# A change to a kernel

A Trainium2 kernel in raw Bass. Each change is traced through the code before it is run; then its result is given, and at the end why.

## The inputs

From the reference program:

~~~python
kernel_name = 'mk_conv_attn_hybrid_d2_conv_nchw256_r4_4fe627'
~~~

The reference program's inputs, by name, type and shape:

~~~text
x: float32 [4, 64, 16, 16]
L0_conv_wq: float32 [8, 64]
L0_conv_bq: float32 [8]
L0_conv_wk: float32 [8, 64]
L0_conv_bk: float32 [8]
L0_conv_wv: float32 [8, 64]
L0_conv_bv: float32 [8]
L0_conv_wo: float32 [64, 8]
L0_conv_bo: float32 [64]
L1_attn_Wcq: float32 [64, 24]
L1_attn_q_norm_w: float32 [24]
L1_attn_Wq_nope: float32 [24, 512]
L1_attn_Wq_rope: float32 [24, 256]
L1_attn_Wckv: float32 [64, 32]
L1_attn_kv_norm_w: float32 [32]
L1_attn_Wk_nope: float32 [32, 512]
L1_attn_Wv: float32 [32, 512]
L1_attn_Wk_rope: float32 [64, 16]
L1_attn_W_imp: float32 [64, 1]
L1_attn_Wsel_k: float32 [64, 768]
L1_attn_Wsel_v: float32 [64, 512]
L1_attn_Wwin_k: float32 [64, 768]
L1_attn_Wwin_v: float32 [64, 512]
L1_attn_Wgate: float32 [64, 3]
L1_attn_Wproj: float32 [512, 64]
L1_ffn_U_i: float32 [64, 64]
L1_ffn_V_i: float32 [64, 64]
L1_ffn_b_i: float32 [64]
L1_ffn_U_f: float32 [64, 64]
L1_ffn_V_f: float32 [64, 64]
L1_ffn_b_f: float32 [64]
L1_ffn_U_c: float32 [64, 64]
L1_ffn_V_c: float32 [64, 64]
L1_ffn_b_c: float32 [64]
L1_ffn_U_o: float32 [64, 64]
L1_ffn_V_o: float32 [64, 64]
L1_ffn_b_o: float32 [64]
~~~

## The kernel

This version passes the check below. Parts that the changes do not touch are left out, as marked.

~~~python
from contextlib import ExitStack
import concourse.bass as bass
from concourse import mybir
F32 = mybir.dt.float32
BF16 = mybir.dt.bfloat16
ALU = mybir.AluOpType
ACT = mybir.ActivationFunctionType
AX = mybir.AxisListType
NB, CH, T = 4, 64, 256
INNER = 8
NH, NOPE, ROPE, VD = 16, 32, 16, 32
HD = NOPE + ROPE
RQ, RKV = 24, 32
WINDOW, KEEP = 32, 128
NP = NH // 2
TB = T // 128
MAXROW, ROPEROW = 32, 48
NGRP = NH // 4
CQ, CKV, IMP, GATE = 0, RQ, RQ + RKV, RQ + RKV + 1
NCAT = GATE + 3
QROW, ONEROW, KROW = CH, CH + RQ, CH + 32
SCALE = float(HD) ** -0.5
PLACED = {"wqa": (QROW, KROW), "wqb": (QROW, KROW), "wk1": (KROW, 128), "wwa": (0, KROW), "wwb": (0, KROW),
          "wsa": (0, KROW), "wsb": (0, KROW), "wkr": (0, KROW), "wv1": (KROW, 128), "wwv": (0, CH), "wsv": (0, CH)}
FIRST = ("pair", "ident", "wqk", "bqk", "wv2", "wo9", "bv9")
AWAKE = 3
END_AWAKE = (7, 7)
STEPS = 8
def conv_attn_lstm(nc, d, out):
    with ExitStack() as ctx:
        def sb(name, shape, dt=F32):
            return ctx.enter_context(nc.sbuf_tensor(name, shape, dt))
        def sem(name):
            return ctx.enter_context(nc.semaphore(name))
        c = {k: sb("w_" + k, [128 if k in PLACED else d[k].shape[0], *d[k].shape[1:]]) for k in d if k != "x"}
        ident, ones = c["ident"], c["ones"]
        ident16 = sb("ident16", [128, 128], BF16)
        masks16 = sb("masks16", [128, 4, 128], BF16)
        corner16 = sb("corner16", [128, 2, 32], BF16)
        krw = sb("krw", [128, 2, 128])
        u_half = sb("u_half", [CH + 1, 3, CH])
        v_half = sb("v_half", [128, 3, CH])
        xc = sb("xc", [128, 2, T])
        yc = sb("yc", [128, 2, T])
        qc, kc = sb("qc", [CH, 2, T]), sb("kc", [CH, 2, T])
        bnc = sb("bnc", [128, 2, 6])
        mvc = sb("mvc", [128, 2, 2])
        gsum = sb("gsum", [128, 4])
        grp = sb("grp", [128, 4])
# ... lines 50 to 66 left out
        rstd = sb("rstd", [128, NB * TB])
        tokT = sb("tokT", [128, NB + 1, T])
        cat = sb("cat", [128, NB * TB, NCAT])
        sq = sb("sq", [128, NB * TB, RQ + RKV])
# ... lines 71 to 80 left out
        pos = sb("pos", [128, TB, NB])
        xsT = sb("xsT", [128, NB + 1, KEEP])
        tok_b, xs_b = sb("tok_b", [128, T]), sb("xs_b", [128, KEEP])
        QT = sb("QT", [128, NP, 2, T])
        K1, KW = (sb(n, [128, NP, T]) for n in ("K1", "KW"))
        KS = sb("KS", [128, NP, KEEP])
        krp = sb("krp", [128, T])
        V1, VW = (sb(n, [128, TB, NH, VD + 1]) for n in ("V1", "VW"))
        VS = sb("VS", [128, NH, VD + 1])
# ... lines 90 to 98 left out
        oT = sb("oT", [128, NGRP, 128])
        xn2T = sb("xn2T", [CH + 1, T + STEPS, NB])
        x2T = sb("x2T", [CH, NB, T])
        y = cp[0:CH, 0:NB, :]
        hh = sb("hh", [128, 2 * STEPS, NB])
        hs = sb("hs", [CH, 2, STEPS, NB])
        half = sb("half", [CH, STEPS, NB])
        scan = sb("scan", [CH, 56])
        bank = [ctx.enter_context(nc.psum_tensor(f"bank{i}", [128, 512], F32)) for i in range(8)]
        names = """w_first w_ready x_ready dve act pe pool pool_c staged pjd_ready pjd_free pja_ready pja_free
            rp_ready rp_done sm_ready sm_free cn_ready cn_free mx_ready mt_ready mtv_done mta_done
            x2_done q_low hs_ready st_ready ex_done ec_ready ec_done pv_done o_ready o_free oc_ready ot_ready ot_done y_ready
            xs_ready h_ready g_in t_gate c_new t_cell hc_ready y_done out_done tail tail_done""".split()
        S = {n: sem(n) for n in names}
        block = ctx.enter_context(nc.Block())
        later = [k for k in c if k not in FIRST]
        nf, nw = len(FIRST), len(later)
        D = {}
        A_ = {"exp": 0, "cpt1": 9, "cpt3": 10, "gate": 11}
        E_BANK, P_BANK = (6, 7, 0, 1), (2, 3, 4, 5)
        def projections(qb):
            q, keys = slice(128 * qb, 128 * qb + 128), slice(0, 128 * qb + 128)
            w = lambda k, p, n: [c[k][:, i, :] for i in range(p, p + n)]
            units = [("rope", krp[:, keys].unsqueeze(1), [krw[:, 0, :]], [krw[:, 1, :]], tok_b[:, keys], keys)]
            n1 = 512 // keys.stop
            for p in range(0, NP, 2):
                units.append(("query", QT[:, p:p + 2, :, q], w("wqa", p, 2), w("wqb", p, 2), tok_b[:, q], q))
                units.append(("rope", KW[:, p:p + 2, q], w("wwa", p, 2), w("wwb", p, 2), tok_b[:, q], q))
                units.append(("rope", KS[:, p:p + 2, :], w("wsa", p, 2), w("wsb", p, 2), xs_b[:, :], slice(0, KEEP)))
                if p % n1 == 0:
                    units.append(("plain", K1[:, p:p + n1, keys], w("wk1", p, n1), [], tok_b[:, keys], keys))
            if qb == 1:
                k = slice(128 - WINDOW, 128)
                units.append(("rope", KW[:, :, k], w("wwa", 0, NP), w("wwb", 0, NP), tok_b[:, k], k))
            return units
        def value_units(qb):
            own = [(V1[:, kb], tok_b[:, 128 * kb:128 * kb + 128], c["wv1"]) for kb in range(qb + 1)]
            own += [(VW[:, kb], tok_b[:, 128 * kb:128 * kb + 128], c["wwv"]) for kb in range(qb + 1)]
            return own + [(VS[:, :, :], xs_b[:, :], c["wsv"])]
        UNITS, VALUES = [projections(qb) for qb in range(TB)], [value_units(qb) for qb in range(TB)]
        ND = [len(u) for u in UNITS]
        NR = [sum(k != "plain" for k, *_ in u) for u in UNITS]
        NV = [len(u) for u in VALUES]
        RING, AUX, OUT, CELL, GATES = 3, 3, 4, 6, 7
        SLOTS = T // TB // NB
        P_SLOTS, M_SLOTS = 8, 6
        E_SLOT = P_SLOTS + M_SLOTS
        MT_SLOTS, EC_SLOTS = (E_SLOT - 2, E_SLOT + 1), (E_SLOT - 1, E_SLOT + 3)
        def unit_slot(qb, n):
            return n * P_SLOTS // ND[qb]
        def max_slot(h):
            return P_SLOTS + h * M_SLOTS // NH
        def out_slot(g):
            return min(E_SLOT + 4 * g + 6, SLOTS - 1)
        def before(qb, b, per_batch):
            return b * per_batch[qb] + qb * NB * per_batch[0]
        def same(qb, b, n):
            return before(qb, b, (n, n))
        @block.sync
        def _(sp):
            xv = d["x"].rearrange("(j h) c n -> h c j n", h=2)
            for h in range(2):
                sp.dma_start(xc[64 * h:64 * h + 64, :, :], xv[h]).then_inc(S["x_ready"], 16)
            for k in FIRST:
                sp.dma_start(c[k][...], d[k][...]).then_inc(S["w_first"], 16)
            sp.wait_ge(S["y_done"], T // STEPS)
            sp.dma_start(out.rearrange("b c n -> c b n"), y[:, :, :]).then_inc(S["out_done"], 16)
            sp.wait_ge(S["out_done"], 16)
        PE = {n: i + 1 for i, n in enumerate(
            "gsum qk wvo vw energy0 energy1 energy2 energy3 ptr0 ptr1 ptr2 ptr3 pv xnT0 xnT1 cat tokT0 tokT1 "
            "gate srow pos selT".split())}
        @block.gpsimd
        def _(pool):
            made = [0]
            def const(ins):
                made[0] += 1
                ins.then_inc(S["pool_c"], 1)
                pool.wait_ge(S["pool_c"], made[0])
            for k, (r0, r1) in PLACED.items():
                t = krw if k == "wkr" else c[k]
                if r0 > 0:
                    const(nc.gpsimd.memset(t[0:r0], 0.0))
                if r1 < 128:
                    const(nc.gpsimd.memset(t[r1:128], 0.0))
            const(nc.gpsimd.memset(tok[:, :, ONEROW:KROW], 1.0))
            const(nc.gpsimd.memset(xsT[CH:128, :, :], 1.0))
            const(nc.gpsimd.memset(xn2T[CH:CH + 1, :, :], 1.0))
            const(nc.gpsimd.memset(mx[:, :, :], 0.0))
            const(nc.gpsimd.memset(QT[64:128, :, 0, :], 0.0))
            const(nc.gpsimd.memset(QT[0:64, :, 1, :], 0.0))
            const(nc.gpsimd.memset(V1[:, :, :, VD:VD + 1], 1.0))
            const(nc.gpsimd.memset(VW[:, :, :, VD:VD + 1], 1.0))
            const(nc.gpsimd.memset(VS[:, :, VD:VD + 1], 1.0))
            const(nc.gpsimd.memset(hh[:, :, :], 0.0))
            const(nc.gpsimd.memset(scan[:, :], 0.0))
            const(nc.gpsimd.memset(xn2T[0:CH, T:T + STEPS, :], 0.0))
            const(nc.gpsimd.memset(half[:, :, :], 0.5))
            nc.gpsimd.memset(hs[:, 0, :, :], 0.0).then_inc(S["hs_ready"], 1)
            nc.gpsimd.memset(hs[:, 1, :, :], 0.0).then_inc(S["hs_ready"], 1)
            const(nc.gpsimd.memset(scan[:, 1:13:3], 1.0))
            const(nc.gpsimd.memset(scan[:, 17:29:3], 1.0))
            D["const"] = made[0]
            def stage(b):
                nc.gpsimd.tensor_copy(tok_b[:, :], tokT[:, b, :]).then_inc(S["staged"], 1)
                nc.gpsimd.tensor_copy(xs_b[:, :], xsT[:, b, :]).then_inc(S["staged"], 1)
            def attention(b, qb, outputs=None):
                u = q = 0
                for n, (kind, dst, wa, _, x, at) in enumerate(UNITS[qb]):
                    if kind == "plain":
                        continue
                    cols = len(wa) * (at.stop - at.start)
                    pool.wait_ge(S["pjd_free"], before(qb, b, ND) + n + 1)
                    src = [t[:, u % 3, 0:cols].rearrange("p (g n) -> p g n", g=len(wa)) for t in (ra, rb)]
                    u += 1
                    if kind == "query":
                        q += 1
                        nc.gpsimd.tensor_tensor(dst[0:64, :, 0, :], src[0][0:64], src[1][0:64],
                                                ALU.add).then_inc(S["q_low"], 1)
                        pool.wait_ge(S["q_low"], same(qb, b, NGRP) + q)
                        nc.gpsimd.tensor_tensor(dst[64:128, :, 1, :], src[0][64:128], src[1][64:128],
                                                ALU.add).then_inc(S["rp_done"], 1)
                        pool.wait_ge(S["rp_done"], before(qb, b, NR) + u)
                    else:
                        nc.gpsimd.tensor_tensor(dst, src[0], src[1], ALU.add).then_inc(S["rp_done"], 1)
                pool.wait_ge(S["pja_ready"], before(qb, b, NV) + NV[qb])
                pool.wait_ge(S["pjd_ready"], before(qb, b, ND) + ND[qb])
                if outputs:
                    outputs(b, 0)
                stage(b + 1)
                if outputs:
                    outputs(b, 1)
                for n in range(NGRP):
                    pool.wait_ge(S["o_free"], same(qb, b, NGRP) + n + 1)
                    if n >= 2:
                        pool.wait_ge(S["ot_ready"], same(qb, b, NGRP) + n - 1)
                    part = [oprod[:, n % 2, 4 * j:4 * j + 4, :].rearrange("p h v -> p (h v)") for j in range(3)]
                    nc.gpsimd.tensor_tensor(osum[:, n % 2, 0, :], part[0], part[1], ALU.add).then_inc(S["pool"], 1)
                    pool.wait_ge(S["pool"], same(qb, b, NGRP) + n + 1)
                    nc.gpsimd.tensor_tensor(osum[:, n % 2, 1, :], osum[:, n % 2, 0, :], part[2],
                                            ALU.add).then_inc(S["oc_ready"], 1)
                    if outputs and n == 1:
                        outputs(b, 2)
            def chunk_outputs(k, u):
                pool.wait_ge(S["h_ready"], (k + u + 1) * STEPS + 1)
                nc.gpsimd.tensor_tensor(hs[:, u % 2, :, :], hh[0:CH, u % 2 * STEPS:(u % 2 + 1) * STEPS, :],
                                        half[:, :, :], ALU.mult).then_inc(S["hs_ready"], 1)
                pool.wait_ge(S["hs_ready"], k + u + 3)
                cols = bass.ds((k + u) * STEPS, STEPS)
                nc.gpsimd.tensor_tensor(y[:, :, cols], x2T[:, :, cols],
                                        hs[:, u % 2, :, :].rearrange("p t b -> p b t"),
                                        ALU.add).then_inc(S["y_done"], 1)
            pool.wait_ge(S["xs_ready"], 1)
            const(nc.gpsimd.tensor_copy(tokT[:, NB, :], tokT[:, 0, :]))
            const(nc.gpsimd.tensor_copy(xsT[:, NB, :], xsT[:, 0, :]))
            stage(0)
            with pool.Fori(0, NB) as b:
                attention(b, 0)
            pool.wait_ge(S["tail_done"], 2)
            with pool.Fori(0, NB) as b:
                attention(b, 1, lambda b, u: chunk_outputs(b * (SLOTS // STEPS), u))
                chunk_outputs(b * (SLOTS // STEPS), 3)
            pool.wait_ge(S["tail_done"], 4)
            with pool.Fori(0, T // TB // STEPS // 2) as kk:
                for u in range(2):
                    chunk_outputs(kk * 2 + T // TB // STEPS, u)
        @block.vector
        def _(dve):
            count = [0]
            def inc(ins):
                ins.then_inc(S["dve"], 1)
                count[0] += 1
                return count[0]
            def after(value):
                dve.wait_ge(S["dve"], value)
            def link(ins):
                after(inc(ins))
            v = nc.vector
            def rsqrt(y, x, n):
                i, t = rint[:, 0:n], rtmp[:, 0:n]
                link(v.tensor_scalar(i, x.bitcast(mybir.dt.int32), 1, None, ALU.logical_shift_right))
                link(v.tensor_scalar(y.bitcast(mybir.dt.int32), i, -1.0, float(0x5F3759DF), ALU.mult, ALU.add))
                for _ in range(3):
                    link(v.scalar_tensor_tensor(out=t, in0=y, scalar=-0.5, in1=y, op0=ALU.mult, op1=ALU.mult))
                    link(v.tensor_tensor(t, t, x, ALU.mult))
                    link(v.scalar_tensor_tensor(out=y, in0=t, scalar=1.5, in1=y, op0=ALU.add, op1=ALU.mult))
# ... lines 284 to 293 left out
            dve.wait_ge(S["w_first"], 16 * nf)
            inc(v.tensor_copy(ident16[:, :], ident[:, :]))
            dve.wait_ge(S["pe"], PE["gsum"])
            link(v.tensor_copy(grp[:, :], bank[0][:, 0:4]))
# ... lines 298 to 322 left out
            for e in range(4):
                dve.wait_ge(S["pe"], PE[f"energy{e}"])
                src = bank[E_BANK[e]][:, :].rearrange("p (a n) -> p a n", a=2)
                D[f"cmax{e}"] = inc(v.tensor_reduce(cmax[:, 2 * e:2 * e + 2], src, AX.X, ALU.max, negate=True))
            for e in range(2):
                dve.wait_ge(S["pe"], PE[f"ptr{2 * e}"])
# ... lines 329 to 331 left out
            dve.wait_ge(S["w_ready"], 16 * nw)
            inc(v.tensor_copy(masks16[:, :, :], c["masks"][:, :, :]))
            inc(v.tensor_copy(corner16[:, :, :], c["corner"][:, :, :]))
            inc(v.tensor_scalar(u_half[:, 1:3, :], c["u3"][:, 1:3, :], 0.5, None, ALU.mult))
            inc(v.tensor_copy(u_half[:, 0, :], c["u3"][:, 0, :]))
# ... lines 337 to 362 left out
            for e in range(2):
                dve.wait_ge(S["pe"], PE[f"xnT{e}"])
                D["xnT"] = inc(v.tensor_copy(tokT[0:CH, 2 * e:2 * e + 2, :],
                                             bank[e][0:CH, :].rearrange("p (a n) -> p a n", a=2)))
            dve.wait_ge(S["pe"], PE["cat"])
# ... lines 368 to 371 left out
            link(v.tensor_reduce(ssq[:, 1, :], sq[:, :, RQ:IMP], AX.X, ALU.add))
            inc(v.tensor_scalar(ssq[:, 0, :], ssq[:, 0, :], 1.0 / RQ, 1e-6, ALU.mult, ALU.add))
            link(v.tensor_scalar(ssq[:, 1, :], ssq[:, 1, :], 1.0 / RKV, 1e-6, ALU.mult, ALU.add))
            rsqrt(rms[:, :, :].rearrange("p k a -> p (k a)"), ssq[:, :, :].rearrange("p k a -> p (k a)"), 16)
            inc(v.tensor_tensor(tok[:, :, QROW:ONEROW], cat[:, :, CQ:CKV],
                                rms[:, 0, :].unsqueeze(2).broadcast_to([128, 8, RQ]), ALU.mult))
            D["cqn"] = inc(v.tensor_tensor(tok[:, :, KROW:128], cat[:, :, CKV:IMP],
                                           rms[:, 1, :].unsqueeze(2).broadcast_to([128, 8, RKV]), ALU.mult))
            for a in range(8):
                D["diag"] = inc(v.tensor_scalar(diag[:, a, :], ident[:, :], cat[:, a, IMP:IMP + 1], None, ALU.mult))
            for e in range(2):
                dve.wait_ge(S["pe"], PE[f"tokT{e}"])
                inc(v.tensor_scalar(tokT[CH:128, 2 * e:2 * e + 2, :],
                                    bank[3 + e][CH:128, :].rearrange("p (a n) -> p a n", a=2),
                                    c["qkn"][CH:128, 0:1], None, ALU.mult))
            dve.wait_ge(S["pe"], PE["gate"])
            link(v.tensor_copy(gsm[:, :, :], bank[7][:, 0:3 * NB].rearrange("p (b g) -> p b g", g=3)))
            link(v.tensor_reduce(gm1[:, :], gsm[:, :, :], AX.X, ALU.max))
            D["gsm"] = inc(v.tensor_tensor(gsm[:, :, :], gsm[:, :, :],
                                           gm1[:, :].unsqueeze(2).broadcast_to([128, NB, 3]), ALU.subtract))
            dve.wait_ge(S["pe"], PE["srow"])
            def row(a):
                return bank[a // 4][:, 256 * ((a // 2) % 2):256 * ((a // 2) % 2) + 256]
            for a in range(8):
                n = inc(v.scalar_tensor_tensor(out=eqs[:, a, :], in0=row(a), scalar=cat[:, a, IMP:IMP + 1],
                                               in1=c["tie"][:, a % 2, :], op0=ALU.is_equal, op1=ALU.mult))
            after(n)
# ... lines 399 to 416 left out
            dve.wait_ge(S["pe"], PE["selT"])
            dve.wait_ge(S["pool_c"], D["const"])
            v.tensor_copy(xsT[0:CH, 0:NB, :], bank[3][0:CH, :].rearrange("p (b n) -> p b n", b=NB)
                          ).then_inc(S["xs_ready"], 1)
            D["phase1"] = count[0]
            v.memset(cm[:, :], 0.0).then_inc(S["x2_done"], 1)
            def attention(b, qb, step):
                nseg = 3 + qb
                u = 0
                def rotate(n):
# ... lines 427 to 441 left out
                    C, R = (t[:, at].unsqueeze(1).broadcast_to([128, g, w]) for t in (c["cos"], c["sin"]))
# ... lines 443 to 445 left out
                def maxima(h):
                    dve.wait_ge(S["sm_ready"], same(qb, b, NH) + h + 1)
                    v.tensor_reduce(nm[:, h, 0:nseg], bank[h % RING][:, 0:128 * nseg].rearrange(
                        "p (s n) -> p s n", s=nseg), AX.X, ALU.max).then_inc(S["sm_free"], 1)
# ... lines 450 to 467 left out
                def max_rows(e):
                    dve.wait_ge(S["mt_ready"], same(qb, b, 2) + e + 1)
                    v.tensor_copy(QT[MAXROW:MAXROW + 3, 4 * e:4 * e + 4, 0, 128 * qb:128 * qb + 128],
                                  bank[AUX][MAXROW:MAXROW + 3, :].rearrange("p (g n) -> p g n", g=4)
                                  ).then_inc(S["mtv_done"], 1)
                def outputs(n):
                    dve.wait_ge(S["pv_done"], same(qb, b, NH) + 4 * n + 4)
                    O = bank[OUT + n % 2][:, 0:12 * (VD + 1)].rearrange("p (a n) -> p a n", n=VD + 1)
# ... lines 476 to 503 left out
                v.tensor_tensor(x2[:, 2 * b + qb, :], x1[:, 2 * b + qb, :], bank[AUX][:, 0:CH],
                                ALU.add).then_inc(S["x2_done"], 1)
            def tail(qb):
                dve.wait_ge(S["x2_done"], NB * (qb + 1) + 1)
                D["xn2"].append(layer_norm(xn, x2, qb, TB))
                cols = slice(128 * qb, 128 * qb + 128)
                dve.wait_ge(S["tail"], 2 * qb + 1)
                v.tensor_copy(xn2T[0:CH, cols, :].rearrange("p t b -> p b t"),
                              bank[0][0:CH, :].rearrange("p (b n) -> p b n", b=NB)).then_inc(S["tail_done"], 1)
                dve.wait_ge(S["tail"], 2 * qb + 2)
                v.tensor_copy(x2T[:, :, cols],
                              bank[1][0:CH, :].rearrange("p (b n) -> p b n", b=NB)).then_inc(S["tail_done"], 1)
            def step(t, s):
                slot = s % (2 * STEPS)
                prev = (s - 1) % (2 * STEPS)
                dve.wait_ge(S["h_ready"], t + s + 1)
                v.scalar_tensor_tensor(out=scan[:, 18:30:3], in0=hh[0:CH, prev, :], scalar=0.5,
                                       in1=bank[CELL][0:CH, 2:12:3], op0=ALU.mult,
                                       op1=ALU.mult).then_inc(S["hc_ready"], 1)
                dve.wait_ge(S["hc_ready"], t + s + 1)
                dve.wait_ge(S["t_gate"], t + s + 1)
                v.tensor_tensor_scan(bank[CELL][0:CH, 0:12], scan[:, 0:12], scan[:, 16:28], 0.0, ALU.mult,
                                     ALU.add).then_inc(S["c_new"], 1)
                dve.wait_ge(S["t_cell"], t + s + 1)
                if s % STEPS == 0:
                    dve.wait_ge(S["hs_ready"], chunk(t) + s // STEPS + 1)
                v.scalar_tensor_tensor(out=hh[0:CH, slot, :], in0=scan[:, 30:42:3], scalar=1.0,
                                       in1=bank[CELL][0:CH, 16:20], op0=ALU.add, op1=ALU.mult).then_inc(S["h_ready"], 1)
            D["attn"], D["xn2"] = [count[0]], []
            with dve.Fori(0, NB) as b:
# ... lines 534 to 536 left out
            D["attn"].append(count[0])
            dve.wait_ge(S["pool_c"], D["const"])
            v.memset(bank[CELL][0:CH, 0:12], 0.0).then_inc(S["h_ready"], 1)
            with dve.Fori(0, NB) as b:
                chunk = lambda t: b * (SLOTS // STEPS)
# ... lines 542 to 550 left out
        def _(act):
# ... lines 552 to 568 left out
            def attention(b, qb, step):
                def values(m):
                    act.wait_ge(S["pja_ready"], before(qb, b, NV) + m + 1)
                    a_.activation(VALUES[qb][m][0][:, :, 0:VD], bank[AUX][:, :].rearrange("p (h v) -> p h v", v=VD),
                                  ACT.Copy).then_inc(S["pja_free"], 1)
                def max_rows(e):
                    act.wait_ge(S["mtv_done"], same(qb, b, 2) + e + 1)
                    a_.activation(QT[64 + MAXROW:64 + MAXROW + 3, 4 * e:4 * e + 4, 1, 128 * qb:128 * qb + 128],
                                  bank[AUX][64 + MAXROW:64 + MAXROW + 3, :].rearrange("p (g n) -> p g n", g=4),
                                  ACT.Copy).then_inc(S["mta_done"], 1)
                def exponentials(h):
                    cols = 128 * (3 + qb)
                    act.wait_ge(S["st_ready"], same(qb, b, NH) + h + 1)
                    if h >= 3:
                        act.wait_ge(S["pv_done"], same(qb, b, NH) + h - 2)
                    a_.activation(et[:, h % 3, 0:cols], bank[(h + 1) % RING][:, 0:cols], ACT.Exp,
                                  scale=SCALE).then_inc(S["ex_done"], 1)
                def corner(e):
                    act.wait_ge(S["ec_ready"], b * 2 + e + 1)
                    a_.activation(etc[96:128, 8 * e:8 * e + 8, :],
                                  bank[AUX][96:128, 0:256].rearrange("p (h n) -> p h n", n=32),
                                  ACT.Exp, scale=SCALE).then_inc(S["ec_done"], 1)
                def ot_copy(g):
                    act.wait_ge(S["ot_ready"], same(qb, b, NGRP) + g + 1)
                    a_.activation(oT[:, g, :], bank[AUX][:, 0:128], ACT.Copy).then_inc(S["ot_done"], 1)
                for t in range(SLOTS):
                    if step:
                        step(b * SLOTS, t, GATES, 0)
                    if 1 <= t <= NV[qb]:
                        values(t - 1)
                    if t in MT_SLOTS:
                        max_rows(MT_SLOTS.index(t))
                    if t in EC_SLOTS and qb == 1:
                        corner(EC_SLOTS.index(t))
                    if E_SLOT <= t < E_SLOT + NH:
                        exponentials(t - E_SLOT)
                    for g in range(NGRP):
                        if out_slot(g) == t:
                            ot_copy(g)
            def step(t, s, src_bank, chunks):
                o = bank[src_bank + (s // STEPS if chunks else 0)]
                act.wait_ge(S["g_in"], t + s + 1)
                src = o[0:CH, 12 * (s % STEPS):12 * (s % STEPS) + 12]
                dst = scan[:, 2:44].rearrange("p (g x) -> p g x", g=3)[:, :, 0:12:3]
                a_.activation(dst, src.rearrange("p (g b) -> p g b", g=3), ACT.Tanh).then_inc(S["t_gate"], 1)
                act.wait_ge(S["c_new"], t + s + 1)
                a_.activation(bank[CELL][0:CH, 16:20], bank[CELL][0:CH, 2:12:3], ACT.Tanh,
                              scale=0.5).then_inc(S["t_cell"], 1)
            with act.Fori(0, NB) as b:
                attention(b, 0, None)
            with act.Fori(0, NB) as b:
                attention(b, 1, step)
            with act.Fori(0, T // TB // STEPS // 2) as kk:
                for s in range(2 * STEPS):
                    step((kk * 2 + T // TB // STEPS) * STEPS, s, 0, 1)
        @block.tensor
        def _(pe):
            mm, tr = nc.tensor.matmul, nc.tensor.transpose
            def part(out, lhsT, rhs, start):
                return mm(out, lhsT, rhs, start=start, stop=True, skip_group_check=True)
            def done(name, ins):
                ins.then_inc(S["pe"], 1)
                order.append(name)
                assert len(order) == PE[name], name
            order = []
            pe.wait_ge(S["w_first"], 16 * nf)
            pe.wait_ge(S["dve"], D["gsum"])
            done("gsum", mm(bank[0][:, 0:4], c["pair"][:, :], gsum[:, :], start=True, stop=True))
            pe.wait_ge(S["dve"], D["yc"])
            for i in range(2):
                n = mm(bank[i][0:CH, :], c["wqk"][:, i, :], yc[:, :, :].rearrange("p j n -> p (j n)"),
                       start=True, stop=True)
            done("qk", n)
            done("wvo", mm(bank[2][:, 0:CH], c["wv2"][:, :], c["wo9"][0:INNER, :], start=True, stop=True))
            pe.wait_ge(S["dve"], D["wvo"])
            for a in range(8):
                b, kb = a // 2, a % 2
                r = 64 * (b % 2)
                part(bank[3 + b % 2][:, CH * (a // 4 * 2 + kb):CH * (a // 4 * 2 + kb) + CH],
                     yc[r:r + 64, b // 2, 128 * kb:128 * kb + 128], wvo[r:r + 64, :], a % 4 == 0 and a < 4 or a == 2)
            mm(bank[6][:, 0:CH], c["bv9"][:, :], c["wo9"][:, :], start=True, stop=True)
            for a in range(4):
                n = tr(bank[5][:, 128 * a:128 * a + 128], xc[:, a // 2, 128 * (a % 2):128 * (a % 2) + 128], ident[:, :])
            done("vw", n)
            pe.wait_ge(S["dve"], D["xtok"])
            for b in range(NB):
                r, j = 32 * (b % 2), b // 2
                for i in range(TB):
                    n = part(bank[E_BANK[b]][:, 256 * i:256 * i + 256], qc[r:r + INNER, j, 128 * i:128 * i + 128],
                             kc[r:r + INNER, j, :], i == 0)
                done(f"energy{b}", n)
            for b in range(NB):
                pe.wait_ge(S["act"], 2 * b + 2)
                for i in range(4):
                    n = tr(bank[P_BANK[b]][:, 128 * i:128 * i + 128],
                           cp[:, 2 * b + i // 2, 128 * (i % 2):128 * (i % 2) + 128], ident[:, :])
                done(f"ptr{b}", n)
            pe.wait_ge(S["dve"], D["cpt2"])
            pe.wait_ge(S["act"], A_["cpt3"])
            for a in range(8):
                for kb in range(TB):
                    n = part(bank[2][:, CH * a:CH * a + CH], cpt[:, a, kb, :], vw[:, a // 2 * 2 + kb, :],
                             a == 0 and kb == 0)
            done("pv", n)
            def token_transposes(src, rows, banks, names, sem_done):
                for e in range(2):
                    for i in range(4):
                        n = tr(bank[banks[e]][0:rows, 128 * i:128 * i + 128], src[:, 4 * e + i, :], ident[:, :])
                    if sem_done is None:
                        done(names[e], n)
                    else:
                        n.then_inc(sem_done, 1)
            pe.wait_ge(S["dve"], D["xn"])
            token_transposes(xn, CH, (0, 1), ("xnT0", "xnT1"), None)
            pe.wait_ge(S["dve"], D["xnT"])
            pe.wait_ge(S["w_ready"], 16 * nw)
            for a in range(8):
                n = part(bank[2][:, NCAT * a:NCAT * a + NCAT], tokT[0:CH, a // 2, 128 * (a % 2):128 * (a % 2) + 128],
                         c["wcat"][:, :], a == 0)
            done("cat", n)
            pe.wait_ge(S["dve"], D["cqn"])
            pe.wait_ge(S["pool_c"], D["const"])
            token_transposes(tok, 128, (3, 4), ("tokT0", "tokT1"), None)
            for t in range(TB):
                n = mm(bank[7][:, 0:3 * NB], ones[:, :], cat[:, t:8:2, GATE:GATE + 3], start=t == 0, stop=t == 1)
            done("gate", n)
            pe.wait_ge(S["dve"], D["diag"])
            for a in range(8):
                n = part(bank[a // 4][:, 128 * (a % 4):128 * (a % 4) + 128], ones[:, :], diag[:, a, :], a % 4 == 0)
            done("srow", n)
            pe.wait_ge(S["dve"], D["sel"])
            part(bank[2][:, 0:NB], c["lt"][:, :], sel[:, :, 0], True)
            part(bank[2][:, NB:2 * NB], c["lt"][:, :], sel[:, :, 1], False)
            done("pos", part(bank[2][:, NB:2 * NB], ones[:, :], sel[:, :, 0], False))
            pe.wait_ge(S["dve"], D["psel"])
            for a in range(8):
                n = part(bank[3][0:CH, KEEP * (a // 2):KEEP * (a // 2) + KEEP], xn[:, a, :], diag[:, a, :], a == 0)
            done("selT", n)
            def keep_awake(n, o):
                for _ in range(n):
                    mm(o[:, :], ident16[:, :], masks16[:, :, :].rearrange("p a n -> p (a n)"), start=True, stop=True)
            def attention(b, qb, step):
                q, nk = slice(128 * qb, 128 * qb + 128), 128 * (qb + 1)
                def project(n):
                    kind, _, wa, wb, x, at = UNITS[qb][n]
                    o, w = bank[n % RING], at.stop - at.start
                    if n >= RING:
                        pe.wait_ge(S["pjd_free"], before(qb, b, ND) + n - RING + 1)
                    for i in range(len(wa)):
                        last = part(o[:, w * i:w * i + w], wa[i], x, i == 0)
                    for i in range(len(wb)):
                        last = part(o[:, T + w * i:T + w * i + w], wb[i], x, False)
                    last.then_inc(S["pjd_ready"], 1)
                def values_in(m):
                    if m == 0:
                        pe.wait_ge(S["x2_done"], same(qb, b, 1) + 1)
                    else:
                        pe.wait_ge(S["pja_free"], before(qb, b, NV) + m)
                    _, x, w = VALUES[qb][m]
                    mm(bank[AUX][:, :], x, w[:, :], start=True, stop=True).then_inc(S["pja_ready"], 1)
                def scores(h):
                    Q, p, o = QT[:, h // 2, h % 2, q], h // 2, bank[h % RING]
                    if h % 4 == 0:
                        pe.wait_ge(S["rp_done"], before(qb, b, NR) + 1 + 3 * (h // 4 + 1))
                    if h < RING:
                        pe.wait_ge(S["pjd_free"], before(qb, b, ND) + ND[qb] - RING + 1 + h)
                    else:
                        pe.wait_ge(S["sm_free"], same(qb, b, NH) + h - RING + 1)
                    part(o[:, 0:nk], Q, K1[:, p, 0:nk], True)
                    part(o[:, nk:nk + 128], Q, KS[:, p, :], False)
                    part(o[:, nk + 128:nk + 256], Q, KW[:, p, q], False)
                    part(o[:, nk - 128:nk], ident16[:, :], masks16[:, 0, :], False)
                    part(o[:, nk + 128:nk + 256], ident16[:, :], masks16[:, 2, :], False).then_inc(S["sm_ready"], 1)
                def corner():
                    pe.wait_ge(S["pja_free"], before(qb, b, NV) + NV[qb])
                    pe.wait_ge(S["rp_done"], before(qb, b, NR) + NR[qb])
                    for h in range(NH):
                        o = bank[AUX][0:32, 32 * h:32 * h + 32]
                        part(o, QT[:, h // 2, h % 2, 128:160], KW[:, h // 2, 96:128], h == 0)
                        last = part(o, ident16[0:32, 0:32], corner16[0:32, 0, :], False)
                    last.then_inc(S["cn_ready"], 1)
                def max_transposes(e):
                    pe.wait_ge(S["mx_ready"], same(qb, b, 2) + e + 1)
                    if e == 0:
                        pe.wait_ge(S["pja_free"], before(qb, b, NV) + NV[qb])
                    elif qb == 0:
                        pe.wait_ge(S["mta_done"], same(qb, b, 2) + 1)
                    else:
                        pe.wait_ge(S["ec_done"], b * 2 + 1)
                    for p in range(4):
                        last = tr(bank[AUX][:, 128 * p:128 * p + 128], mx[:, 4 * e + p, :], ident[:, :])
                    last.then_inc(S["mt_ready"], 1)
                def scores_t(h):
# ... lines 762 to 771 left out
                    part(o[:, nk + 128:nk + 256], KW[:, p, q], Q, False)
                    part(o[:, nk - 128:nk], ident16[:, :], masks16[:, 1, :], False)
                    part(o[:, nk + 128:nk + 256], ident16[:, :], masks16[:, 3, :], False).then_inc(S["st_ready"], 1)
                def corner_t(e):
                    pe.wait_ge(S["mta_done"], same(qb, b, 2) + e + 1)
                    for h in range(8 * e, 8 * e + 8):
                        o = bank[AUX][96:128, 32 * (h % 8):32 * (h % 8) + 32]
                        part(o, KW[:, h // 2, 96:128], QT[:, h // 2, h % 2, 128:160], h % 8 == 0)
                        last = part(o, ident16[96:128, 96:128], corner16[96:128, 1, :], False)
                    last.then_inc(S["ec_ready"], 1)
                def values(h):
                    g = h // 4
                    pe.wait_ge(S["ex_done"], same(qb, b, NH) + h + 1)
                    if h % 8 == 0 and qb == 1:
                        pe.wait_ge(S["ec_done"], b * 2 + h // 8 + 1)
                    if h % 4 == 0 and g >= 2:
                        pe.wait_ge(S["o_free"], same(qb, b, NGRP) + g - 1)
                    o = [bank[OUT + g % 2][:, (4 * j + h % 4) * (VD + 1):(4 * j + h % 4 + 1) * (VD + 1)]
                         for j in range(3)]
                    e = [et[:, h % 3, 128 * i:128 * i + 128] for i in range(4)]
                    for kb in range(qb + 1):
                        part(o[0], e[kb], V1[:, kb, h, :], kb == 0)
                    part(o[1], e[qb + 1], VS[:, h, :], True)
                    last = part(o[2], e[qb + 2], VW[:, qb, h, :], True)
                    if qb == 1:
                        last = part(o[2][0:32, :], etc[96:128, h, :], VW[96:128, 0, h, :], False)
                    last.then_inc(S["pv_done"], 1)
                def out_t(g):
                    pe.wait_ge(S["oc_ready"], same(qb, b, NGRP) + g + 1)
                    if g >= 1:
                        pe.wait_ge(S["ot_done"], same(qb, b, NGRP) + g)
                    elif qb == 0:
                        pe.wait_ge(S["mta_done"], same(qb, b, 2) + 2)
                    tr(bank[AUX][:, 0:128], osum[:, g % 2, 1, :], ident[:, :]).then_inc(S["ot_ready"], 1)
                pe.wait_ge(S["staged"], same(qb, b, 2) + 2)
                for t in range(SLOTS):
                    if step:
                        step(b * SLOTS, t)
                    for n in range(ND[qb]):
                        if unit_slot(qb, n) == t:
                            project(n)
                    if 1 <= t <= NV[qb]:
                        values_in(t - 1)
                    if t == P_SLOTS + 1 and qb == 1:
                        corner()
                    for h in range(NH):
                        if max_slot(h) == t:
                            scores(h)
                    if t in MT_SLOTS:
                        max_transposes(MT_SLOTS.index(t))
                    if t in EC_SLOTS and qb == 1:
                        corner_t(EC_SLOTS.index(t))
                    if E_SLOT <= t < E_SLOT + NH:
                        scores_t(t - E_SLOT)
                    if E_SLOT < t <= E_SLOT + NH:
                        values(t - E_SLOT - 1)
                    for g in range(NGRP):
                        if out_slot(g) == t:
                            if g == NGRP - 1:
                                keep_awake(END_AWAKE[qb], bank[0])
                            out_t(g)
                keep_awake(2, bank[0])
                pe.wait_ge(S["ot_done"], same(qb, b, NGRP) + NGRP)
                for g in range(NGRP):
                    last = mm(bank[AUX][:, 0:CH], oT[:, g, :], c["wproj"][:, g, :], start=g == 0, stop=g == NGRP - 1)
                last.then_inc(S["y_ready"], 1)
            def tail(qb):
                pe.wait_ge(S["dve"], D["xn2"][qb])
                for i, src in enumerate((xn, x2)):
                    for b in range(NB):
                        n = tr(bank[i][0:CH, 128 * b:128 * b + 128], src[:, TB * b + qb, :], ident[:, :])
                    n.then_inc(S["tail"], 1)
                pe.wait_ge(S["tail_done"], 2 * qb + 2)
            def gate_inputs(o, first):
                for g in range(3):
                    part(o[0:CH, 0:12 * STEPS].rearrange("p (t g b) -> p t g b", g=3, b=NB)[:, :, g, :],
                         u_half[:, g, :], xn2T[:, bass.ds(first, STEPS), :], g == 0)
            def state_part(o, t, s):
                for g in range(3):
                    at = 12 * (s % STEPS) + 4 * g
                    last = part(o[0:CH, at:at + 4], v_half[:, g, :], hh[:, (s - 1) % (2 * STEPS), :], False)
                last.then_inc(S["g_in"], 1)
            def step_beside(t, s):
                pe.wait_ge(S["h_ready"], t + s + 1)
                if s % STEPS == 0:
                    gate_inputs(bank[GATES], t + s)
                state_part(bank[GATES], t, s)
            with pe.Fori(0, NB) as b:
                attention(b, 0, None)
            tail(0)
            with pe.Fori(0, NB) as b:
                attention(b, 1, step_beside)
            tail(1)
            gate_inputs(bank[0], T // TB)
            with pe.Fori(0, T // TB // STEPS // 2) as kk:
                k = kk * 2 + T // TB // STEPS
                for s in range(2 * STEPS):
                    pe.wait_ge(S["h_ready"], k * STEPS + s + 1)
                    u = s // STEPS
                    state_part(bank[u], k * STEPS, s)
                    if s % STEPS == 0:
                        gate_inputs(bank[1 - u], (k + u + 1) * STEPS)
                    keep_awake(AWAKE, bank[5])
def _host(inputs):
    import numpy as np
# ... lines 877 to 890 left out
    a["wcat"] = np.concatenate([i["L1_attn_" + n] for n in ("Wcq", "Wckv", "W_imp", "Wgate")], 1)
    a["qkn"] = np.ones((128, 1), f)
    a["qkn"][QROW:ONEROW, 0], a["qkn"][KROW:, 0] = i["L1_attn_q_norm_w"], i["L1_attn_kv_norm_w"]
    def heads(rows, nope, rope, one):
        w = np.zeros((2, rows, NP, 2, 64), f)
        if nope is not None:
            w[0, :len(nope), :, :, 0:NOPE] = nope.reshape(-1, NP, 2, NOPE)
        if rope is not None:
            r = rope.reshape(-1, NP, 2, 2, ROPE // 2)
            w[0, :len(rope), :, :, ROPEROW:] = r.reshape(-1, NP, 2, ROPE)
            w[1, :len(rope), :, :, ROPEROW:] = r[:, :, :, ::-1].reshape(-1, NP, 2, ROPE)
        if one is not None:
            w[0, ONEROW, :, :, MAXROW + one] = 1.0
        return w.reshape(2, rows, NP, 128)
# ... lines 905 to 935 left out
    corner = np.where(r[None] > r[:, None], f(0), low)
# ... lines 937 to 940 left out
def kernel(**inputs):
    import concourse.bacc as _bacc
    from concourse.bass_utils import run_bass_kernel_spmd as _run
    arrays = _host(inputs)
    nc = _bacc.Bacc("TRN2", target_bir_lowering=False, num_devices=1)
    d = {k: nc.dram_tensor(k + "_dram", v.shape, mybir.dt.from_np(v.dtype), kind="ExternalInput").ap()
         for k, v in arrays.items()}
    out = nc.dram_tensor("out_dram", (NB, CH, T), F32, kind="ExternalOutput").ap()
    conv_attn_lstm(nc, d, out)
    r = _run(nc, [{k + "_dram": v for k, v in arrays.items()}], core_ids=[0])
    return r.results[0]["out_dram"].reshape(NB, CH, 16, 16)
~~~

## The check

Each version is built for the chip and then run in the instruction-level simulator with its race detector on. The run must end, and the outputs must be finite and agree with the reference within bounds. A version can fail by a data race, a semaphore race, a deadlock, NaN or inf, wrong values, a read of memory that it has not written, or a refusal by the build. The simulator fills memory that was never written with NaN and refuses most reads of bytes that still belong to an earlier tile.

## Change 1, to the kernel above

~~~diff
--- before.py
+++ after.py
@@ -34,6 +34,7 @@
             return ctx.enter_context(nc.semaphore(name))
         c = {k: sb("w_" + k, [128 if k in PLACED else d[k].shape[0], *d[k].shape[1:]]) for k in d if k != "x"}
         ident, ones = c["ident"], c["ones"]
+        idle16 = sb("idle16", [128, 512], BF16)
         ident16 = sb("ident16", [128, 128], BF16)
         masks16 = sb("masks16", [128, 4, 128], BF16)
         corner16 = sb("corner16", [128, 2, 32], BF16)
@@ -108,7 +109,7 @@
         names = """w_first w_ready x_ready dve act pe pool pool_c staged pjd_ready pjd_free pja_ready pja_free
             rp_ready rp_done sm_ready sm_free cn_ready cn_free mx_ready mt_ready mtv_done mta_done
             x2_done q_low hs_ready st_ready ex_done ec_ready ec_done pv_done o_ready o_free oc_ready ot_ready ot_done y_ready
-            xs_ready h_ready g_in t_gate c_new t_cell hc_ready y_done out_done tail tail_done""".split()
+            tok_ready xs_ready h_ready g_in t_gate c_new t_cell hc_ready y_done out_done tail tail_done""".split()
         S = {n: sem(n) for n in names}
         block = ctx.enter_context(nc.Block())
         later = [k for k in c if k not in FIRST]
@@ -174,6 +175,7 @@
                 made[0] += 1
                 ins.then_inc(S["pool_c"], 1)
                 pool.wait_ge(S["pool_c"], made[0])
+            const(nc.gpsimd.memset(idle16[:, :], 0.0))
             for k, (r0, r1) in PLACED.items():
                 t = krw if k == "wkr" else c[k]
                 if r0 > 0:
@@ -247,10 +249,12 @@
                 nc.gpsimd.tensor_tensor(y[:, :, cols], x2T[:, :, cols],
                                         hs[:, u % 2, :, :].rearrange("p t b -> p b t"),
                                         ALU.add).then_inc(S["y_done"], 1)
+            pool.wait_ge(S["tok_ready"], 1)
+            nc.gpsimd.tensor_copy(tok_b[:, :], tokT[:, 0, :]).then_inc(S["staged"], 1)
+            const(nc.gpsimd.tensor_copy(tokT[:, NB, :], tokT[:, 0, :]))
             pool.wait_ge(S["xs_ready"], 1)
-            const(nc.gpsimd.tensor_copy(tokT[:, NB, :], tokT[:, 0, :]))
+            nc.gpsimd.tensor_copy(xs_b[:, :], xsT[:, 0, :]).then_inc(S["staged"], 1)
             const(nc.gpsimd.tensor_copy(xsT[:, NB, :], xsT[:, 0, :]))
-            stage(0)
             with pool.Fori(0, NB) as b:
                 attention(b, 0)
             pool.wait_ge(S["tail_done"], 2)
@@ -381,9 +385,10 @@
                 D["diag"] = inc(v.tensor_scalar(diag[:, a, :], ident[:, :], cat[:, a, IMP:IMP + 1], None, ALU.mult))
             for e in range(2):
                 dve.wait_ge(S["pe"], PE[f"tokT{e}"])
-                inc(v.tensor_scalar(tokT[CH:128, 2 * e:2 * e + 2, :],
-                                    bank[3 + e][CH:128, :].rearrange("p (a n) -> p a n", a=2),
-                                    c["qkn"][CH:128, 0:1], None, ALU.mult))
+                done = v.tensor_scalar(tokT[CH:128, 2 * e:2 * e + 2, :],
+                                       bank[3 + e][CH:128, :].rearrange("p (a n) -> p a n", a=2),
+                                       c["qkn"][CH:128, 0:1], None, ALU.mult)
+            done.then_inc(S["tok_ready"], 1)
             dve.wait_ge(S["pe"], PE["gate"])
             link(v.tensor_copy(gsm[:, :, :], bank[7][:, 0:3 * NB].rearrange("p (b g) -> p b g", g=3)))
             link(v.tensor_reduce(gm1[:, :], gsm[:, :, :], AX.X, ALU.max))
@@ -630,16 +635,23 @@
                 ins.then_inc(S["pe"], 1)
                 order.append(name)
                 assert len(order) == PE[name], name
+            def keep_awake(n, o):
+                for _ in range(n):
+                    mm(o[:, :], idle16[:, 0:128], idle16[:, :], start=True, stop=True)
             order = []
+            pe.wait_ge(S["pool_c"], 1)
+            keep_awake(16, bank[7])
             pe.wait_ge(S["w_first"], 16 * nf)
             pe.wait_ge(S["dve"], D["gsum"])
             done("gsum", mm(bank[0][:, 0:4], c["pair"][:, :], gsum[:, :], start=True, stop=True))
+            keep_awake(8, bank[7])
             pe.wait_ge(S["dve"], D["yc"])
             for i in range(2):
                 n = mm(bank[i][0:CH, :], c["wqk"][:, i, :], yc[:, :, :].rearrange("p j n -> p (j n)"),
                        start=True, stop=True)
             done("qk", n)
             done("wvo", mm(bank[2][:, 0:CH], c["wv2"][:, :], c["wo9"][0:INNER, :], start=True, stop=True))
+            keep_awake(2, bank[7])
             pe.wait_ge(S["dve"], D["wvo"])
             for a in range(8):
                 b, kb = a // 2, a % 2
@@ -650,6 +662,7 @@
             for a in range(4):
                 n = tr(bank[5][:, 128 * a:128 * a + 128], xc[:, a // 2, 128 * (a % 2):128 * (a % 2) + 128], ident[:, :])
             done("vw", n)
+            keep_awake(6, bank[7])
             pe.wait_ge(S["dve"], D["xtok"])
             for b in range(NB):
                 r, j = 32 * (b % 2), b // 2
@@ -663,6 +676,7 @@
                     n = tr(bank[P_BANK[b]][:, 128 * i:128 * i + 128],
                            cp[:, 2 * b + i // 2, 128 * (i % 2):128 * (i % 2) + 128], ident[:, :])
                 done(f"ptr{b}", n)
+            keep_awake(3, bank[7])
             pe.wait_ge(S["dve"], D["cpt2"])
             pe.wait_ge(S["act"], A_["cpt3"])
             for a in range(8):
@@ -678,14 +692,17 @@
                         done(names[e], n)
                     else:
                         n.then_inc(sem_done, 1)
+            keep_awake(26, bank[7])
             pe.wait_ge(S["dve"], D["xn"])
             token_transposes(xn, CH, (0, 1), ("xnT0", "xnT1"), None)
+            keep_awake(4, bank[7])
             pe.wait_ge(S["dve"], D["xnT"])
             pe.wait_ge(S["w_ready"], 16 * nw)
             for a in range(8):
                 n = part(bank[2][:, NCAT * a:NCAT * a + NCAT], tokT[0:CH, a // 2, 128 * (a % 2):128 * (a % 2) + 128],
                          c["wcat"][:, :], a == 0)
             done("cat", n)
+            keep_awake(20, bank[7])
             pe.wait_ge(S["dve"], D["cqn"])
             pe.wait_ge(S["pool_c"], D["const"])
             token_transposes(tok, 128, (3, 4), ("tokT0", "tokT1"), None)
@@ -696,17 +713,16 @@
             for a in range(8):
                 n = part(bank[a // 4][:, 128 * (a % 4):128 * (a % 4) + 128], ones[:, :], diag[:, a, :], a % 4 == 0)
             done("srow", n)
+            keep_awake(30, bank[7])
             pe.wait_ge(S["dve"], D["sel"])
             part(bank[2][:, 0:NB], c["lt"][:, :], sel[:, :, 0], True)
             part(bank[2][:, NB:2 * NB], c["lt"][:, :], sel[:, :, 1], False)
             done("pos", part(bank[2][:, NB:2 * NB], ones[:, :], sel[:, :, 0], False))
+            keep_awake(8, bank[7])
             pe.wait_ge(S["dve"], D["psel"])
             for a in range(8):
                 n = part(bank[3][0:CH, KEEP * (a // 2):KEEP * (a // 2) + KEEP], xn[:, a, :], diag[:, a, :], a == 0)
             done("selT", n)
-            def keep_awake(n, o):
-                for _ in range(n):
-                    mm(o[:, :], ident16[:, :], masks16[:, :, :].rearrange("p a n -> p (a n)"), start=True, stop=True)
             def attention(b, qb, step):
                 q, nk = slice(128 * qb, 128 * qb + 128), 128 * (qb + 1)
                 def project(n):
@@ -812,11 +828,11 @@
                             project(n)
                     if 1 <= t <= NV[qb]:
                         values_in(t - 1)
-                    if t == P_SLOTS + 1 and qb == 1:
-                        corner()
                     for h in range(NH):
                         if max_slot(h) == t:
                             scores(h)
+                    if t == P_SLOTS + 2 and qb == 1:
+                        corner()
                     if t in MT_SLOTS:
                         max_transposes(MT_SLOTS.index(t))
                     if t in EC_SLOTS and qb == 1:
@@ -836,6 +852,7 @@
                     last = mm(bank[AUX][:, 0:CH], oT[:, g, :], c["wproj"][:, g, :], start=g == 0, stop=g == NGRP - 1)
                 last.then_inc(S["y_ready"], 1)
             def tail(qb):
+                keep_awake(30, bank[7])
                 pe.wait_ge(S["dve"], D["xn2"][qb])
                 for i, src in enumerate((xn, x2)):
                     for b in range(NB):
~~~

### Trace

1. The hunks in order.
 - `idle16` is added, [128, 512] BF16 in SBUF.
 - Semaphore `tok_ready` is added.
 - Pool zeroes `idle16` as its first `const`.
 - Pool's `stage(0)` is split: `tok_b` and `tokT[:, NB]` follow `tok_ready`, `xs_b` and `xsT[:, NB]` follow `xs_ready`.
 - DVE's two `tokT[CH:128]` writes leave the `dve` count; the second raises `tok_ready`.
 - `keep_awake` moves up, reads `idle16`, and is called with `bank[7]` before many phase-1 waits (16, 8, 2, 6, 3, 26, 4, 20, 30, 8).
 - `corner()` moves from slot 9, before the scores, to slot 10, after them.
 - `tail` gains 30 idle matmuls into `bank[7]`.

2. `idle16` and its first read. Pool runs `const(nc.gpsimd.memset(idle16[:, :], 0.0))` first, so `pool_c` = 1 means that this memset is complete. PE's `pe.wait_ge(S["pool_c"], 1)` precedes every `keep_awake`. Each later `const` is issued only after the preceding value has arrived, so no other increment can supply that 1. The operands are 128 stationary columns and 512 moving columns, bf16; the output is 512 fp32, one bank. Legal. `D["const"]` is taken from `made[0]` after the loop and grows by one by itself.

3. Pool's split staging. Does `tok_b` see both row halves of `tokT`? Rows 0:64 come from the `xnT` copies, which DVE issued and PE waited for before `cat`. Rows 64:128 come from the two `tensor_scalar` writes; only the one for e=1 (batches 2, 3) raises `tok_ready`, while Pool reads batch 0 from e=0. The Trainium skill gives VectorE a strict FIFO queue with a pipeline drain after each operation, and says a held or later op starts after the pipe empties; on top of that e=1 waits for `PE["tokT1"]`. The e=0 write is thus ahead of the increment on one in-order engine. `staged` still reaches 2 before the loop: one from `tok_b`, one from `xs_b`. `xs_b` follows `xs_ready`, raised by the `xsT` copy. `pool_c` gains one from `tokT[:, NB]` before `xsT` is written, but DVE asks only for `D["const"]`, already reached.

4. DVE counts. `inc` returns `count[0]` when traced, so every later `D[...]` drops by two with the instructions. `D["diag"]` is set before the removed pair and does not change. The old counts of the pair were not stored under any name. No threshold goes astray.

5. Idle matmuls up to `vw`. Bank 7 has no user before `energy1`: the printed writes use banks 0, 1, 2, 3, 4, 5, 6. PE starts and completes matmuls in program order, so 16 + 8 + 2 + 6 zero products land before `energy1`, whose first part has `start` true at i=0 and clears the bits.

6. `keep_awake(3, bank[7])` after `ptr3`. Could DVE or ACT still be reading `energy1`? `E_BANK[1]` is 7. `ptr3` waits for `S["act"]` ≥ 8, two ACT increments per batch, and its transposes read `cp`, the result for batch 3. By the pattern 2b+2, batch 1 was finished at 4. DVE's `cmax1` read precedes ACT's use of it. The ACT lines are left out, but `ptr1` already needs batch 1's output in `cp`. Nothing printed contradicts the order, so this is taken as closed.

7. `keep_awake(26)`, `(4)` and `(20)`. After `pv`, after `xnT1` and after `cat`, bank 7 holds only dead energies. The next real content is `gate`: `mm(bank[7][:, 0:3 * NB], ...)`, 12 columns, with `start` at t=0, after the 20 in PE order. Clean.

8. `keep_awake(30, bank[7])` after `srow`. Who still needs bank 7? DVE does: `dve.wait_ge(S["pe"], PE["gate"])` and then `link(v.tensor_copy(gsm[:, :, :], bank[7][:, 0:3 * NB]...))`. PE's route from `gate` to the idle matmuls is: `done("gate", n)`, `pe.wait_ge(S["dve"], D["diag"])`, eight `srow` matmuls into banks 0 and 1, `done("srow", n)`, then 30 writes of all 512 columns of bank 7.

9. Does the `D["diag"]` wait cover the `gsm` copy? DVE's order is: eight `diag` writes, `D["diag"]` = the eighth's count; then the wait for `tokT0`, a write; the wait for `tokT1`, a write; the wait for `gate`; then the `gsm` copy. The count is reached before the copy, and may be reached even before PE issues `tokT0`. The next PE wait, on `D["sel"]`, stands after the 30 matmuls. `PE["srow"]` makes DVE wait for PE, not the reverse. So no edge runs from the `gsm` read to the idle writes. Before the change the next write of bank 7 was far later, behind `D["sel"]`; the earlier matmuls of `srow` touch other banks.

10. Consequence by timing. DVE has two 512-element PSUM-source operations to run between `tokT` and the `gsm` copy, while PE has two small gate matmuls and eight 128-column ones. The copy may run before, beside or after the zero products. If after, the gates become zeros; if beside, the Trainium skill calls it a `PSUM_COLLISION` for TensorE writing while VectorE reads one bank and quadrant. In every schedule the pair is unordered, which a race detector reports.

11. Remaining places. `keep_awake(8)` after `pos` follows the `D["sel"]` wait; `sel` comes from lines left out, but its count follows `gsm` in DVE's order, so the read is over. In `tail(1)`, ACT's last `step` (t=31) reads bank 7 before `ot_copy(3)`, as `out_slot(3)` = min(32, 31) = 31; PE waits for `ot_done` at the end of attention, so the bank is free. In `tail(0)` it has no reader.

12. `corner()` at slot 10. At that slot PE first issues `scores(6)` and `scores(7)` (36//16 = 2 and 42//16 = 2), needing `sm_free` from h=3 and h=4. The DVE reader of `cn_ready` is among the lines left out, so whether its slot agrees is not settled. `values_in` ended at slot 5, and the `pja_free` wait guards AUX.

13. Weighing. The fault met first, and independent of timing, is the unordered pair on bank 7: 30 PE writes after `srow` against DVE's `gsm` read of the gate product. Wrong gates are a possible further result on some schedules, and `corner` stays open but comes later. The forecast is a data race.

Verdict before the run: it fails with a data race (chance of passing: 4 in 100).

### Result

The version failed with a data race.

~~~text
PsumBankConflict: PSUM bank conflict (core 0): DVE READ(bank7) and the earlier PE WRITE(bank7) both use PSUM bank 7, partitions 0-31, and nothing orders them: the earlier instruction is PE instruction #178 and engine DVE is only synchronized with PE instructions through #168.
Prior Instruction I-2702 :  PE Matmult out=[dt.float32@bank7_set:[[512, 128], [1, 512]]] in=[dt.bfloat16@idle16_set:[[512, 128], [1, 512]], dt.bfloat16@idle16_set:[[512, 128], [1, 128]]] start_tensor_calc=True stop_tensor_calc=True tile_size=(128, 128) tile_position=(0, 0) 
Current Instruction I-718 : DVE TensorCopy wait:S[pe]>=19 out=[dt.float32@gsm_set:[[12, 128], [1, 12]]] in=[dt.float32@bank7_set:[[512, 128], [1, 12]]]  update:S[dve]++1
~~~

## Trying a fix

Step 9 found it: DVE's `gsm` copy, waiting for `S[pe]>=19` (`gate`), is instruction I-718; PE #178, I-2702, is one of the 30 `idle16` matmuls after `srow`. PE needs DVE's count through `D["gsm"]` before overwriting bank 7.

~~~diff
--- before.py
+++ after.py
@@ -714,4 +714,5 @@
                 n = part(bank[a // 4][:, 128 * (a % 4):128 * (a % 4) + 128], ones[:, :], diag[:, a, :], a % 4 == 0)
             done("srow", n)
+            pe.wait_ge(S["dve"], D["gsm"])
             keep_awake(30, bank[7])
             pe.wait_ge(S["dve"], D["sel"])
~~~

`D["gsm"]` is counted after the linked bank 7 copy, so all 30 idle writes follow the read. DVE reaches that count needing only `gate`, which PE has already issued, and PE waits later for `D["sel"]` anyway, so no cycle arises. Counts and space stay as they were. The remaining risk is `corner()` at slot 10, whose DVE reader is left out and could give a deadlock that this race hid. Chance of passing: 84 in 100.

The patched version passed the check.

The patched version passed, so in the simulator the wait for `D["gsm"]` orders the idle block and `corner()` at slot 10 does not deadlock; it was not run on a chip. The patch cures the fault and keeps every line of the change. It gives up the overlap of the 30 matmuls with the `gsm` copy, and also with the `gm1` reduction and the subtraction, which do not read bank 7.

## Why change 1 failed

The rule that decides the case, in the Trainium skill's PSUM page, is that two engines using one bank and quadrant need an order between them. Before the change DVE's read of the gate product was covered by `D["sel"]`, a count that comes after the copy and that PE awaited before any further write to bank 7.

On hardware the results could be wrong (not run): a collision error with wrong data, or zeros copied in place of the gate product.

The trace in hindsight. Steps 8 and 9 decided it: PE's only wait on DVE between `gate` and the idle block is `D["diag"]`, reached before the copy.

Step 3 is false at "a held or later op starts after the pipe empties": the Trainium skill's VectorE page says that an op that is not held starts earlier, and that the drain is no data-visibility fence. The single `tok_ready` increment for two writes therefore rests on that step's argument less firmly than stated; the patched version keeps it, and its pass settles it for the simulator only.

Step 7 is false at "bank 7 holds only dead energies": the three idle matmuls of step 6 have already overwritten all 512 columns with zeros; its conclusion stands, as nothing live is lost. Step 10 goes too far at "the gates become zeros": the printed lines show only that `gsm` would hold zeros, and what the gates become is computed in lines left out. Step 6 rested on the left-out ACT lines. Step 12 left `corner()` open; the patched version has it at the same slot, so the simulator accepts it.

To carry over. When filler matmuls are added to a PSUM bank, find each earlier read or write by another engine of the quadrants that the filler writes, and check that a wait PE performs before the filler is met only after that access has ended; a count the other engine reaches earlier does not protect it.
